# A change to a kernel

A Trainium2 kernel in raw Bass for eight cores. Each change is traced through the code before it is run; then its result is given, and at the end why.

## The inputs

From the reference program:

~~~python
kernel_name = 'mk_seq_preln_d1_jaxref_1024_0ae786'
def setup_inputs(seed: int = 0):
    np.random.seed(seed)
    _w = jnp.asarray
    def _L0_attn_setup():
        import jax, jax.numpy as jnp
        import numpy as np
        DIMS = 1024
        STATE = 2 * DIMS
        EPS = 1e-08
        def _rmsnorm(v, scale):
            d = v.shape[-1]
            n = jnp.sqrt(jnp.sum(v * v, axis=-1, keepdims=True)) * d ** (-0.5)
            return scale * v / (n + EPS)
        key = jax.random.key(seed)
        ks = jax.random.split(key, 5)
        x = jax.random.normal(ks[0], (4, 2048, DIMS), dtype=jnp.float32)
        ls_scale = jnp.ones((DIMS // 2,), dtype=jnp.float32)
        rs_scale = jnp.ones((DIMS // 2,), dtype=jnp.float32)
        split_scale = jnp.full((DIMS,), 0.1, dtype=jnp.float32)
        sk = (1.0 / DIMS) ** 0.5
        Wk = jax.random.uniform(ks[1], (DIMS, STATE), jnp.float32, -sk, sk)
        Wugg = jax.random.uniform(ks[2], (DIMS, 3 * STATE), jnp.float32, -sk, sk)
        so = (1.0 / STATE) ** 0.5
        Wout = jax.random.uniform(ks[3], (STATE, DIMS), jnp.float32, -so, so)
        return {'x': x, 'ls_scale': ls_scale, 'rs_scale': rs_scale, 'split_scale': split_scale, 'Wk': Wk, 'Wugg': Wugg, 'Wout': Wout}
    _L0_attn_in = _L0_attn_setup()
    def _L0_ffn_setup():
        import jax, jax.numpy as jnp
        import numpy as np
        D_MODEL, D_FF, N_EXPERTS, TOP_K = (1024, 4096, 4, 2)
        B, S = (4, 2048)
        key = jax.random.key(seed)
        ks = jax.random.split(key, 7)
        s_r = 1.0 / np.sqrt(D_MODEL)
        s_f = 1.0 / np.sqrt(D_FF)
        return {'x': jax.random.normal(ks[0], (B, S, D_MODEL), dtype=jnp.float32), 'Wr': jax.random.uniform(ks[1], (D_MODEL, N_EXPERTS), jnp.float32, -s_r, s_r), 'br': jnp.zeros((N_EXPERTS,), jnp.float32), 'W1': jax.random.uniform(ks[2], (N_EXPERTS, D_MODEL, D_FF), jnp.float32, -s_r, s_r), 'b1': jax.random.uniform(ks[3], (N_EXPERTS, D_FF), jnp.float32, -s_r, s_r), 'W2': jax.random.uniform(ks[4], (N_EXPERTS, D_FF, D_MODEL), jnp.float32, -s_f, s_f), 'b2': jax.random.uniform(ks[5], (N_EXPERTS, D_MODEL), jnp.float32, -s_f, s_f)}
    _L0_ffn_in = _L0_ffn_setup()
    _d = {
        "L0_attn_x": _L0_attn_in["x"],
        "L0_attn_ls_scale": _L0_attn_in["ls_scale"],
        "L0_attn_rs_scale": _L0_attn_in["rs_scale"],
        "L0_attn_split_scale": _L0_attn_in["split_scale"],
        "L0_attn_Wk": _L0_attn_in["Wk"],
        "L0_attn_Wugg": _L0_attn_in["Wugg"],
        "L0_attn_Wout": _L0_attn_in["Wout"],
        "L0_ffn_Wr": _L0_ffn_in["Wr"],
        "L0_ffn_br": _L0_ffn_in["br"],
        "L0_ffn_W1": _L0_ffn_in["W1"],
        "L0_ffn_b1": _L0_ffn_in["b1"],
        "L0_ffn_W2": _L0_ffn_in["W2"],
        "L0_ffn_b2": _L0_ffn_in["b2"],
    }
    _x0 = _d["L0_attn_x"]
    _d["L0_attn_x"] = jax.random.normal(jax.random.fold_in(jax.random.key(seed), 1), (8, 4096, 1024), dtype=_x0.dtype)
    del _x0
    return _d
~~~

## The kernel

This version passes the check below. Parts that the changes do not touch are left out, as marked.

~~~python
import contextlib
import numpy as np
import concourse.bass as bass
import concourse.mybir as mybir
from concourse.bass_utils import run_bass_kernel_spmd
F32 = mybir.dt.float32
BF16 = mybir.dt.bfloat16
I32 = mybir.dt.int32
AF = mybir.ActivationFunctionType
ALU = mybir.AluOpType
AX = mybir.AxisListType
D = 1024
S = 4096
STN = 2048
DFF = 4096
NE = 4
T = 512
MT = 4
KC = 8
NG = 4
NCH = S // T
NT = S // 128
JF = 32
NFULL = 2 * S // T - NE + 1
NMORE = NE - 1
NB = NFULL + NE + NMORE
CAP = S + T
NSLOT = NE * CAP
PAD = S
R = 13
LN_EPS = 1e-5
RMS_EPS = 1e-8
SEMS = ("l_c l_b1v l_x0 l_x1 l_x2 l_x3 l_x4 l_x5 l_x6 l_x7 l_wa0 l_wa1 l_wa2 l_wa3 l_wx l_wo l_wrb l_tini st_o0 st_o1 st_o2 st_o3 l_om0 l_om1 "
# ... lines 34 to 39 left out
LAG = 5
LATE = 16
FIRST = 3
JPOS = 12
JEXP = 8
def block_order():
    order = [("full", q) for q in range(NFULL - NE)]
    for e in range(NE):
        order += [("end", e), ("full", NFULL - NE + e)]
    return order + [("full", NFULL + q) for q in range(NMORE)]
ORDER = block_order()
NQ = NFULL + NMORE
def entry(b):
    kind, k = ORDER[b]
    return k if kind == "full" else NQ + k
def unit_order():
    units = []
    for g in range(NG):
        if g in (0, NG - 1):
            units += [(g, c, jj) for c in range(NCH) for jj in range(4)]
        else:
            units += [(g, c, jj) for h in range(2) for jj in range(4) for c in range(4 * h, 4 * h + 4)]
    return units
UNITS = unit_order()
NU = len(UNITS)
LAST = {(g, jj): i for i, (g, c, jj) in enumerate(UNITS)}
def tensor_order():
    seq = []
    for i, (g, c, jj) in enumerate(UNITS):
        seq.append(("P", i))
        if g == 0 and c + 1 < NCH:
            seq += [("T", c + 1, f) for f in ((0,), (1,), (2, 3), ())[jj]]
        if i == 30:
            seq.append(("B", 0))
        if g == NG - 1:
            seq += out_order(i - (NU - 32) - LAG)
    for t in range(32 - LAG, NT):
        seq += out_order(t)
    return seq + [("R", NCH - 1)]
def out_order(t):
    if t < 0:
        return []
    return [("O", t)] + ([("R", t // 4 - 1)] if t % 4 == 2 and t >= 4 else [])
def bank_order(seq):
    bank, before, last, n = {}, {}, {}, 0
    for what in seq:
        for w in {"P": range(4), "R": range(1)}.get(what[0], ()):
            key = what + (w,)
            if what[0] == "R":
                b = 5
            else:
                n = (n + 1) % (6 if what[1] < NU - 32 else 5)
                b = n
            bank[key] = b
            before[key] = last.get(b)
            last[b] = key
    return bank, before
SEQ = tensor_order()
BANK, BEFORE = bank_order(SEQ)
class Own:
    def __init__(self, eng, sem):
        self.eng, self.sem, self.n, self.at = eng, sem, {}, None
    def wait(self):
        if self.at is not None:
            self.eng.wait_ge(self.sem[self.at], self.n[self.at])
    def inc(self, instr, name, by=1):
        instr.then_inc(self.sem[name], by)
        self.n[name] = self.n.get(name, 0) + by
        self.at = name
def gate_value(i, w):
    return 3 * i + {0: 1, 2: 2, 3: 3}[w]
def build_program():
    nc = bass.Bass("TRN2", target_bir_lowering=False)
    x_in = nc.dram_tensor("x_in", [S, D], F32, kind="ExternalInput").ap()
    ls_in = nc.dram_tensor("ls_scale", [512], F32, kind="ExternalInput").ap()
    rs_in = nc.dram_tensor("rs_scale", [512], F32, kind="ExternalInput").ap()
    sp_in = nc.dram_tensor("split_scale", [D], F32, kind="ExternalInput").ap()
    wk_in = nc.dram_tensor("Wk", [D, STN], F32, kind="ExternalInput").ap()
    wugg_in = nc.dram_tensor("Wugg", [D, 3 * STN], F32, kind="ExternalInput").ap()
    wout_in = nc.dram_tensor("Wout", [STN, D], F32, kind="ExternalInput").ap()
    wr_in = nc.dram_tensor("Wr", [D, NE], F32, kind="ExternalInput").ap()
    br_in = nc.dram_tensor("br", [NE], F32, kind="ExternalInput").ap()
    w1_in = nc.dram_tensor("W1", [NE, D, DFF], F32, kind="ExternalInput").ap()
    b1_in = nc.dram_tensor("b1", [NE, DFF], F32, kind="ExternalInput").ap()
    w2_in = nc.dram_tensor("W2", [NE, DFF, D], F32, kind="ExternalInput").ap()
    b2_in = nc.dram_tensor("b2", [NE, D], F32, kind="ExternalInput").ap()
    y_out = nc.dram_tensor("y_out", [S, D], F32, kind="ExternalOutput").ap()
    sW1 = nc.dram_tensor("sW1", [NE, 8, 128, KC, 512], BF16, kind="Internal").ap()
    sW2 = nc.dram_tensor("sW2", [NE, 8, 128, 8, 512], BF16, kind="Internal").ap()
    souts = nc.dram_tensor("souts", [NCH, 128, 12, T], BF16, kind="Internal").ap()
    sxn2 = nc.dram_tensor("sxn2", [S, D], BF16, kind="Internal").ap()
    stab = nc.dram_tensor("stab", [NSLOT, 2], I32, kind="Internal").ap()
    x_t = x_in.rearrange("(t p) d -> t p d", p=128)
    y_t = y_out.rearrange("(t p) d -> t p d", p=128)
    xn2_t = sxn2.rearrange("(t p) d -> t p d", p=128)
# ... lines 135 to 139 left out
    with contextlib.ExitStack() as stack:
        E = stack.enter_context
        idb = E(nc.sbuf_tensor("idb", [128, 128], BF16))
        tri = E(nc.sbuf_tensor("tri", [128, 128], BF16))
        ones = E(nc.sbuf_tensor("ones", [128, 128], BF16))
        sc_sb = E(nc.sbuf_tensor("sc_sb", [128, KC], F32))
        cst = E(nc.sbuf_tensor("cst", [128, 2], F32))
        brb = E(nc.sbuf_tensor("brb", [128, NE], F32))
        iuv = E(nc.sbuf_tensor("iuv", [128, NE, NE], I32))
        eoff = E(nc.sbuf_tensor("eoff", [128, 16], F32))
        ids = E(nc.sbuf_tensor("ids", [128, NT], I32))
        hcar = E(nc.sbuf_tensor("hcar", [128, 16], F32))
        bnb = E(nc.sbuf_tensor("bnb", [128, MT, 2, 6], F32))
        mv = E(nc.sbuf_tensor("mv", [128, MT, 2, 2], F32))
        st4 = E(nc.sbuf_tensor("st4", [128, 2, MT], F32))
        tt = E(nc.sbuf_tensor("tt", [128, 12], F32))
        ln = E(nc.sbuf_tensor("ln", [128, 12], F32))
        sq = E(nc.sbuf_tensor("sq", [128, 12], F32))
        g8 = E(nc.sbuf_tensor("g8", [128, MT, 2], F32))
        m1 = E(nc.sbuf_tensor("m1", [128, NT], F32))
        aa = E(nc.sbuf_tensor("aa", [128, NT], F32))
        bb = E(nc.sbuf_tensor("bb", [128, NT], F32))
        nm8 = E(nc.sbuf_tensor("nm8", [128, MT, 2], F32))
        sm = E(nc.sbuf_tensor("sm", [128, NT, 2], F32))
        m2n = E(nc.sbuf_tensor("m2n", [128, NT], F32))
        ssq = E(nc.sbuf_tensor("ssq", [128, NT], F32))
        brd = E(nc.sbuf_tensor("brd", [128, NE], F32))
        lnv2 = E(nc.sbuf_tensor("lnv2", [128, NT], F32))
        r2 = E(nc.sbuf_tensor("r2", [128, NT], F32))
        nb2 = E(nc.sbuf_tensor("nb2", [128, NT], F32))
        lraw = E(nc.sbuf_tensor("lraw", [128, NT, NE], F32))
        lg = E(nc.sbuf_tensor("lg", [128, MT, NE], F32))
        mx = E(nc.sbuf_tensor("mx", [128, MT], F32))
        ex = E(nc.sbuf_tensor("ex", [128, MT, NE], F32))
        gt = E(nc.sbuf_tensor("gt", [128, 2, MT, NE, NE], F32))
        lu = E(nc.sbuf_tensor("lu", [128, 2, NE, NE], F32))
        win = E(nc.sbuf_tensor("win", [128, MT, NE], F32))
        fs = E(nc.sbuf_tensor("fs", [128, 2, MT, NE], F32))
        mkb = E(nc.sbuf_tensor("mkb", [128, MT, NE], BF16))
        cm = E(nc.sbuf_tensor("cm", [128, NE], F32))
        cms = E(nc.sbuf_tensor("cms", [128, NE], F32))
        cmf = E(nc.sbuf_tensor("cmf", [128, NE], BF16))
        wn = E(nc.sbuf_tensor("wn", [128, MT, NE], F32))
        s2 = E(nc.sbuf_tensor("s2", [128, MT], F32))
        slot = E(nc.sbuf_tensor("slot", [128, MT, NE], F32))
        sel = E(nc.sbuf_tensor("sel", [128, 2, MT, NE], F32))
        tabr = E(nc.sbuf_tensor("tabr", [128, 2, 2, MT, 2], I32))
        sidx = E(nc.sbuf_tensor("sidx", [128, 2, 2, MT], I32))
        cmb = E(nc.sbuf_tensor("cmb", [128, NE], BF16))
        cnt = E(nc.sbuf_tensor("cnt", [128, NE], F32))
        p4 = E(nc.sbuf_tensor("p4", [128, MT], F32))
        few = E(nc.sbuf_tensor("few", [128, NE], F32))
        fe = E(nc.sbuf_tensor("fe", [128, 2], F32))
        oh = E(nc.sbuf_tensor("oh", [128, NE], F32))
        kt = E(nc.sbuf_tensor("kt", [128, NE, 8], F32))
        ktg = E(nc.sbuf_tensor("ktg", [128, NE, 8], F32))
        kb = E(nc.sbuf_tensor("kb", [128, NE], F32))
        cb = E(nc.sbuf_tensor("cb", [128, NE], F32))
        bio = E(nc.sbuf_tensor("bio", [128, NQ], F32))
        sch = E(nc.sbuf_tensor("sch", [128, 4, NB], F32))
        pcol = E(nc.sbuf_tensor("pcol", [128, 1], F32))
        schi = E(nc.sbuf_tensor("schi", [128, NQ], I32))
        rem = E(nc.sbuf_tensor("rem", [128, MT, NE], F32))
        dcnt = E(nc.sbuf_tensor("dcnt", [128, NE], F32))
        rti = E(nc.sbuf_tensor("rti", [128, NE + NMORE], I32))
        tix = E(nc.sbuf_tensor("tix", [128, NB, MT], I32))
        b1s = E(nc.sbuf_tensor("b1s", [128, 128], F32))
        b1c = E(nc.sbuf_tensor("b1c", [128, 2, JF], F32))
        tabc = E(nc.sbuf_tensor("tabc", [128, NB, MT, 2], I32))
        phase_a = contextlib.ExitStack()
        A = phase_a.enter_context
        xnT = A(nc.sbuf_tensor("xnT", [128, NCH, KC, T], BF16))
        wa = A(nc.sbuf_tensor("wa", [128, 4, KC, 4, 128], BF16))
        ktile = A(nc.sbuf_tensor("ktile", [128, 2, T + 1], F32))
        ut = A(nc.sbuf_tensor("ut", [128, 2, T], F32))
        hneg = A(nc.sbuf_tensor("hneg", [128, 2, T], F32))
        gob = A(nc.sbuf_tensor("gob", [128, 2, T], BF16))
        ost = A(nc.sbuf_tensor("ost", [128, 4, T], BF16))
        early = contextlib.ExitStack()
        xl = early.enter_context(nc.sbuf_tensor("xl", [128, 8, D], F32))
        xn1 = early.enter_context(nc.sbuf_tensor("xn1", [128, 8, D], BF16))
        idf = early.enter_context(nc.sbuf_tensor("idf", [128, 128], F32))
        b1v = early.enter_context(nc.sbuf_tensor("b1v", [128, 128], F32))
        iii = early.enter_context(nc.sbuf_tensor("iii", [128, 128], I32))
        tini = early.enter_context(nc.sbuf_tensor("tini", [128, NSLOT // 128, 2], I32))
        lsrs = early.enter_context(nc.sbuf_tensor("lsrs", [128, 2, KC], F32))
        early.close()
        late = contextlib.ExitStack()
        wout = late.enter_context(nc.sbuf_tensor("wout", [128, 16, D], BF16))
        wrd = late.enter_context(nc.sbuf_tensor("wrd", [128, NE - 1, D], F32))
        xr = late.enter_context(nc.sbuf_tensor("xr", [128, MT, D], F32))
        om0 = late.enter_context(nc.sbuf_tensor("om0", [128, 16, T], BF16))
        hi = late.enter_context(nc.sbuf_tensor("hi", [128, 2, D], BF16))
        junk = late.enter_context(nc.sbuf_tensor("junk", [128, D], BF16))
        junk2 = late.enter_context(nc.sbuf_tensor("junk2", [128, D], BF16))
        late.close()
        phase_a.close()
        acc = E(nc.sbuf_tensor("acc", [128, MT, D], F32))
        xg = E(nc.sbuf_tensor("xg", [128, MT, D], BF16))
        xT = E(nc.sbuf_tensor("xT", [128, KC, T], BF16))
        ring_x = E(nc.sbuf_tensor("ring_x", [128, 4, 4096], BF16))
        ring_a = E(nc.sbuf_tensor("ring_a", [128, 4, 4096], BF16))
        b2b = E(nc.sbuf_tensor("b2b", [128, 2, D], F32))
        ring_s = E(nc.sbuf_tensor("ring_s", [128, 5136], BF16))
        h1 = E(nc.sbuf_tensor("h1", [128, JF, T], BF16))
        ring_w = E(nc.sbuf_tensor("ring_w", [128, 6144], BF16))
        yg = E(nc.sbuf_tensor("yg", [128, MT, D], F32))
        ring_o = E(nc.sbuf_tensor("ring_o", [128, 2, 4096], BF16))
        ring_j = E(nc.sbuf_tensor("ring_j", [128, 4096], BF16))
        ring = ([ring_x[:, i, :] for i in range(4)] + [ring_a[:, i, :] for i in range(4)]
                + [ring_s[:, 0:4096], ring_o[:, 0, :], ring_o[:, 1, :], ring_w[:, 0:4096], ring_j[:]])
        pb = [E(nc.psum_tensor(f"pb{i}", [128, 512], F32)) for i in range(8)]
        pbb = [pb[i][:].bitcast(BF16) for i in range(8)]
        sem = {n: E(nc.semaphore(n)) for n in SEMS}
        om1 = xnT[:, 0:2].rearrange("p c k t -> p (c k) t")
        wax = om0[:].rearrange("p k t -> p (k t)").rearrange("p (s k w c) -> p s k w c", s=2, w=4, c=128)
        def om(c, k):
            return om0[:, k, :] if c % 2 == 0 else om1[:, (k + 4) % 16, :]
        def weights(g, c, jj):
            if g == 1 and jj < 2:
                return wax[:, jj]
            if (g, c, jj) == (NG - 1, 0, 3):
                return wax[:, 0]
            return wa[:, jj]
        wrraw = xr[:].rearrange("p m d -> p (m d)").rearrange("p (d e) -> p d e", e=NE)
        def conv(gp, k):
            e, i = k // 16, k % 16
            if i < 8:
                gp.dma_start(out=sW1[e, i], in_=w1_p[e][:, :, i * 512:(i + 1) * 512]).then_inc(sem[f"cv{e}"], 16)
            else:
                h, g = (i - 8) // 4, (i - 8) % 4
                gp.dma_start(out=sW2[e, i - 8], in_=w2_p[e, h, g]).then_inc(sem[f"cv{e}"], 16)
        def sync_program(sp):
            def load_x(t):
                if t >= 8:
                    sp.wait_ge(sem["a_x1"], t - 7)
                    if t < 12:
                        sp.wait_ge(sem["v_x1"], t - 7)
                sp.dma_start(out=xl[:, t % 8, :], in_=x_t[t]).then_inc(sem[f"l_x{t % 8}"], 16)
# ... lines 279 to 295 left out
            def load_wr():
                sp.wait_ge(sem["a_x1"], NT)
                sp.wait_ge(sem["p_t1"], 4 * NCH)
                sp.wait_ge(sem["l_tini"], 16)
                sp.wait_ge(sem["p_b1"], 1)
                sp.dma_start(out=xr[:].rearrange("p m d -> p (m d)"),
                             in_=wr_in.rearrange("d e -> (d e)")[None, :].broadcast_to([128, D * NE])
                             ).then_inc(sem["l_wrb"], 16)
            def store_outs(i):
                g, c, jj = UNITS[i]
                sp.wait_ge(sem["v_o"], i + 1)
                sp.dma_start(out=souts[c][:, 4 * g + jj, :], in_=ost[:, i % 4, :]).then_inc(sem[f"st_o{i % 4}"], 16)
            def load_om(c):
                if c == 0:
                    sp.wait_ge(sem["p_a"], 4 * (NU - 28))
                elif c == 1:
                    sp.wait_ge(sem["p_a"], 4 * (NU - 24))
                else:
                    sp.wait_ge(sem["p_o"], 4 * (c - 1))
                for k in range(4):
                    sp.wait_ge(sem[f"st_o{k}"], 16 * (NU - 32) // 4)
                for k in (0, 4, 8):
                    sp.dma_start(out=om0[:, k:k + 4, :] if c % 2 == 0 else om1[:, k + 4:k + 8, :],
                                 in_=souts[c][:, k:k + 4, :]).then_inc(sem[f"l_om{c % 2}"], 16)
            for i, (g, c, jj) in enumerate(UNITS):
# ... lines 321 to 326 left out
                if g < NG - 1:
                    store_outs(i)
            for c in range(NCH):
                load_om(c)
            sp.wait_ge(sem["v_first"], 1)
            sp.wait_ge(sem["a_b1"], 1)
            sp.wait_ge(sem["v_o"], NU)
            def load_biases(b, e):
                sp.dma_start(out=b1c[:, b % 2, :], in_=b1s[:, e * JF:(e + 1) * JF]).then_inc(sem["l_b1"], 16)
                sp.dma_start(out=b2b[:, b % 2, :],
                             in_=b2_in[e][None, :].broadcast_to([128, D])).then_inc(sem["l_b2"], 16)
            def load_piece(b, i, e):
                n = 16 * b + i
                if n >= R:
                    wait_piece_used(sp, n - R)
                elif n < 8:
                    sp.wait_ge(sem["p_a"], 4 * NU)
                elif n == 9:
                    sp.wait_ge(sem["p_o"], 4 * (NCH - 1))
                elif n == 11:
                    sp.wait_ge(sem["v_dot"], NT)
                elif n == 12:
                    sp.wait_ge(sem["a_hi"], NT)
                    for k in range(2):
                        sp.wait_ge(sem[f"st_h{k}"], 16 * NT // 2)
                src = sW1[e, i] if i < 8 else sW2[e, i - 8]
                sp.dma_start(out=ring[n % R], in_=src.rearrange("p k c -> p (k c)")
# ... lines 354 to 367 left out
            def expert_weights(b, e):
                sp.wait_ge(sem[f"cv{e}"], 16 * 16)
                load_biases(b, e)
                for i in range(16):
                    load_piece(b, i, e)
            each_block(sp, block_weights)
        def each_block(eng, body):
            body(0)
            eng.wait_ge(sem["v_sched"], 1)
            used = [eng.alloc_register(f"{eng.engine.name}_used{k}") for k in range(NMORE)]
            for k in range(NMORE):
                eng.reg_load(used[k], rti[0:1, NE + k:NE + k + 1])
            for b in range(1, NB - NMORE):
                body(b)
            more_blocks(eng, body, used)
        def more_blocks(eng, body, used):
            b = NB - len(used)
            with eng.If_ne(used[0], 0):
                body(b)
                if len(used) > 1:
                    more_blocks(eng, body, used[1:])
        def wait_piece_used(eng, n):
            b, i = n // 16, n % 16
            if i < 8:
                eng.wait_ge(sem["p_1"], JF * b + 4 * i + 4)
            else:
                h, g = (i - 8) // 4, (i - 8) % 4
                if g < 3:
                    eng.wait_ge(sem["p_2p"], 6 * b + 3 * h + g + 1)
                else:
                    eng.wait_ge(sem["p_2"], 8 * b + 4 * h + 4)
        def gpsimd_program(gp):
# ... lines 400 to 415 left out
            def load_wa(g, jj, to, s):
                j = 4 * g + jj
                col = slice(j * 128, (j + 1) * 128)
                gp.dma_start(out=to[:, :, 0, :], in_=wugg_p[:, :, 1, col]).then_inc(s, 16)
                gp.dma_start(out=to[:, :, 1, :], in_=wugg_p[:, :, 0, col]).then_inc(s, 16)
                gp.dma_start(out=to[:, :, 2, :], in_=wk_p[:, :, col]).then_inc(s, 16)
                gp.dma_start(out=to[:, :, 3, :], in_=wugg_p[:, :, 2, col]).then_inc(s, 16)
            def load_group(g, jj):
                load_wa(g, jj, weights(g, 1, jj), sem[f"l_wa{jj}"])
            def scatter_table(c):
                gp.wait_ge(sem["v_tab"], c + 1)
                if c == 0:
                    gp.wait_ge(sem["l_tini"], 16)
                for k in range(2):
                    for m in range(MT):
                        gp.indirect_dma_start(
                            out=stab, out_offset=bass.IndirectOffsetOnAxis(ap=sidx[:, c % 2, k, m:m + 1], axis=0),
                            in_=tabr[:, c % 2, k, m, :], in_offset=None,
                            bounds_check=slot_end, oob_is_err=False).then_inc(sem[f"st_t{c % 2}"], 16)
# ... lines 435 to 439 left out
            for i, (g, c, jj) in enumerate(UNITS):
# ... lines 441 to 452 left out
                if i in (52, 60, 68, 76):
# ... lines 454 to 456 left out
                    gp.dma_start(out=wout[:, 4 * k:4 * k + 4, :],
                                 in_=wout_p[:, 4 * k:4 * k + 4, :]).then_inc(sem["l_wo"], 16)
                if i >= 2 and i % 2 == 0 and n_conv < 64 - LATE:
                    gp.wait_ge(sem["p_a"], 4 * (i + 1))
                    conv(gp, n_conv)
                    n_conv += 1
            def load_xr(t):
                if t == 0:
                    gp.wait_ge(sem["v_wr"], 1)
                if t >= 4:
                    gp.wait_ge(sem[f"st_y{t % 4}"], 16 * (t // 4))
                    gp.wait_ge(sem["v_dot"], t - 3)
                    gp.wait_ge(sem["a_hi"], t - 3)
                gp.dma_start(out=xr[:, t % 4, :], in_=x_t[t]).then_inc(sem[f"l_xr{t % 4}"], 16)
            def store_y(t):
                gp.wait_ge(sem["v_add"], t + 1)
                gp.dma_start(out=y_t[t], in_=xr[:, t % 4, :]).then_inc(sem[f"st_y{t % 4}"], 16)
            def store_hi(t):
                gp.wait_ge(sem["a_hi"], t + 1)
                gp.dma_start(out=xn2_t[t], in_=hi[:, t % 2, :]).then_inc(sem[f"st_h{t % 2}"], 16)
            def gather_tab(b):
                if b == 0:
                    gp.wait_ge(sem["v_first"], 1)
                    for i in range(2):
                        gp.wait_ge(sem[f"st_t{i}"], 16 * 8 * (FIRST + 1) // 2)
                if b == 1:
                    gp.wait_ge(sem["v_sched"], 1)
                    for i in range(2):
                        gp.wait_ge(sem[f"st_t{i}"], 16 * 8 * NCH // 2)
                for m in range(MT):
                    gp.indirect_dma_start(
                        out=tabc[:, b, m, :], out_offset=None, in_=stab,
                        in_offset=bass.IndirectOffsetOnAxis(ap=tix[:, entry(b), m:m + 1], axis=0),
                        bounds_check=slot_end, oob_is_err=False).then_inc(sem[f"l_id{b % 2}"], 16)
            def gather_x(b):
                if b == 0:
                    gp.wait_ge(sem["p_a"], 4 * (NU - 32 + 4 * 3))
                    for i in range(2):
                        gp.wait_ge(sem[f"st_h{i}"], 16 * 2 * (FIRST + 1))
                else:
                    gp.wait_ge(sem["p_x"], 4 * b)
                if b == 1:
                    for i in range(2):
                        gp.wait_ge(sem[f"st_h{i}"], 16 * NT // 2)
                gp.wait_ge(sem[f"l_id{b % 2}"], 64 * (b // 2 + 1))
                rows, end = (sxn2, row_end) if b > 0 else (sxn2[0:T * (FIRST + 1)], first_end)
                for m in range(MT):
                    gp.indirect_dma_start(
                        out=xg[:, m, :], out_offset=None, in_=rows,
                        in_offset=bass.IndirectOffsetOnAxis(ap=tabc[:, b, m, 0:1], axis=0),
                        bounds_check=end, oob_is_err=False).then_inc(sem["l_xg"], 16)
            for t in range(3):
                load_xr(t)
            for t in range(NT):
                if t >= 1:
                    store_hi(t - 1)
                if t + 3 < NT:
                    load_xr(t + 3)
                store_y(t)
                if t % 4 == 3 and t >= 4:
                    scatter_table(t // 4 - 1)
                if t == 4 * (FIRST + 2) + 4:
                    gather_tab(0)
                if t == 4 * (FIRST + 2) + 5:
                    gather_x(0)
            store_hi(NT - 1)
            def gather_y(b):
                for m in range(MT):
                    gp.indirect_dma_start(
                        out=yg[:, m, :], out_offset=None, in_=y_out,
                        in_offset=bass.IndirectOffsetOnAxis(ap=tabc[:, b, m, 0:1], axis=0),
                        bounds_check=row_end, oob_is_err=False).then_inc(sem["l_yg"], 16)
            def scatter_y(b):
                kind, k = ORDER[b]
                if kind == "end":
                    gp.wait_ge(sem["v_y"], MT * (k + 1))
                else:
                    gp.wait_ge(sem["v_ev"], 8 * b + 8)
                for m in range(MT):
                    gp.indirect_dma_start(
                        out=y_out, out_offset=bass.IndirectOffsetOnAxis(ap=tabc[:, b, m, 0:1], axis=0),
                        in_=acc[:, m, :], in_offset=None,
                        bounds_check=row_end, oob_is_err=False).then_inc(sem["st_sc"], 16)
                gp.wait_ge(sem["st_sc"], 64 * (b + 1))
            for i in range(4):
                gp.wait_ge(sem[f"st_y{i}"], 16 * NT // 4)
            gp.wait_ge(sem["v_dot"], NT)
            gather_y(0)
            scatter_table(NCH - 1)
            gather_tab(1)
            gather_x(1)
            def block_rows(b):
                if b >= 1:
                    gather_y(b)
                if b + 2 < NB:
                    gather_tab(b + 2)
                if b < LATE // 4:
                    for k in range(4):
                        conv(gp, 64 - LATE + 4 * b + k)
                if b + 2 < NB:
                    gather_x(b + 2)
                scatter_y(b)
                gp.wait_ge(sem["l_xg"], 64 * min(b + 3, NB))
            each_block(gp, block_rows)
        def vector_program(dv):
            own = Own(dv, sem)
            def op(instr, name="v_own"):
                own.inc(instr, name)
                own.wait()
# ... lines 566 to 579 left out
            def set_scales():
                dv.wait_ge(sem["l_c"], 64)
                op(dv.tensor_sub(brd[:], brb[:], brb[:, 0:1].broadcast_to([128, NE])))
                op(dv.tensor_mul(sc_sb[:], lsrs[:, 0, :], lsrs[:, 1, :]), "v_set")
            def apply1_right(m):
                op(dv.tensor_scalar(xn1[:, m, 512:1024], xl[:, m, 512:1024], g8[:, m, 1:2], nm8[:, m, 1:2],
                                    ALU.mult, ALU.add), "v_x1")
            def evict_x1_odd(f):
                dv.wait_ge(sem["p_t1"], f + 1)
                for k in range(2):
                    kc = 2 * f + k
                    op(dv.tensor_scalar(xnT[:, 0, kc, :], pbb[6 + f % 2][:, k * 512:(k + 1) * 512],
                                        sc_sb[:, kc:kc + 1], None, ALU.mult), "v_f")
            def ln1_stats(c, m):
                t = 4 * c + m
                dv.wait_ge(sem[f"l_x{t % 8}"], 16 * (t // 8 + 1))
                for h in range(2):
                    op(dv.bn_stats(bnb[:, m, h, :], xl[:, t % 8, h * 512:(h + 1) * 512]))
                for h in range(2):
                    op(dv.bn_aggr(mv[:, m, h, :], bnb[:, m, h, :]))
            def ln1_var(c):
                q = slice(4 * c, 4 * c + 4)
                t8 = tt[:, 0:8].rearrange("p (m h) -> p m h", h=2)
                if c >= 1:
                    dv.wait_ge(sem["a_r1"], c)
                op(dv.tensor_add(st4[:, 0, :], mv[:, :, 0, 0], mv[:, :, 1, 0]))
                op(dv.tensor_single_scalar(m1[:, q], st4[:, 0, :], 0.5, ALU.mult))
                op(dv.tensor_sub(st4[:, 1, :], mv[:, :, 0, 0], m1[:, q]))
                op(dv.tensor_mul(st4[:, 1, :], st4[:, 1, :], st4[:, 1, :]))
                for h in range(2):
                    op(dv.tensor_add(t8[:, :, h], mv[:, :, h, 1], st4[:, 1, :]))
                op(dv.tensor_add(tt[:, 8:12], t8[:, :, 0], t8[:, :, 1]), "v_st")
# ... lines 612 to 629 left out
            def scan(i):
                g, c, jj = UNITS[i]
                b = i % 2
                dv.wait_ge(sem["p_a"], 4 * i + 2)
                dv.wait_ge(sem["a_g"], gate_value(i, 0))
                op(dv.tensor_mul(ut[:, b, :], pb[BANK["P", i, 1]][:, 0:512], ut[:, b, :]), "v_u")
                dv.wait_ge(sem["a_g"], gate_value(i, 2))
                op(dv.scalar_tensor_tensor(ut[:, b, :], ktile[:, b, 1:T + 1], 1.0, ut[:, b, :],
                                           ALU.subtract, ALU.mult))
                h0 = hcar[:, 0:1] if c == 0 else hcar[:, 1 + jj:2 + jj]
                op(dv.tensor_tensor_scan(hneg[:, b, :], ktile[:, b, 0:T], ut[:, b, :], h0, ALU.mult, ALU.add))
                op(dv.tensor_mul(hcar[:, 1 + jj:2 + jj], hneg[:, b, T - 1:T], ktile[:, b, T:T + 1]))
                dv.wait_ge(sem["a_g"], gate_value(i, 3))
                to = ost[:, i % 4, :]
                if g == NG - 1:
                    to = om(c, 12 + jj)
                    if jj == 0:
                        if c >= 2:
                            dv.wait_ge(sem["p_o"], 4 * (c - 1))
                        else:
                            dv.wait_ge(sem["p_a"], 4 * (NU - 32 + 4 * c))
                elif i >= 4:
                    dv.wait_ge(sem[f"st_o{i % 4}"], 16 * (i // 4))
                op(dv.scalar_tensor_tensor(to, hneg[:, b, :], -1.0, gob[:, b, :], ALU.mult, ALU.mult),
                   "v_o")
            def router_weights():
                dv.wait_ge(sem["l_wrb"], 16)
                for e in range(1, NE):
                    op(dv.tensor_sub(wrd[:, e - 1, :], wrraw[:, :, e], wrraw[:, :, 0]),
                       "v_wr" if e == NE - 1 else "v_own")
            def ln2_sums(t):
                m = t % 4
                dv.wait_ge(sem["a_base"], t + 1)
                dv.wait_ge(sem["p_o"], t + 1)
                for h in range(2):
                    op(dv.scalar_tensor_tensor(xr[:, m, h * 512:(h + 1) * 512], pb[6 + h][:, 0:512], 1.0,
                                               xr[:, m, h * 512:(h + 1) * 512], ALU.mult, ALU.add,
                                               accum_out=sm[:, t, h:h + 1]), "v_add" if h == 1 else "v_own")
                op(dv.tensor_scalar(m2n[:, t:t + 1], sm[:, t, 0:1], sm[:, t, 1:2], -1.0 / D, ALU.add, ALU.mult),
                   "v_m2")
            def ln2_dots(t):
                for e in range(1, NE):
                    op(dv.scalar_tensor_tensor(junk[:], xr[:, t % 4, :], m2n[:, t:t + 1], wrd[:, e - 1, :],
                                               ALU.add, ALU.mult, accum_out=lraw[:, t, e:e + 1]),
                       "v_dot" if e == NE - 1 else "v_own")
# ... lines 675 to 717 left out
            def first_block(bank):
                op(dv.tensor_single_scalar(few[:], bank[:, 16:20], float(T), ALU.is_lt))
                op(dv.scalar_tensor_tensor(fe[:, 0:1], few[:, 1:2], 1.0, few[:, 0:1], ALU.add, ALU.mult))
                op(dv.tensor_copy(schi[:, 0:1], fe[:, 0:1]))
                op(dv.tensor_single_scalar(fe[:, 1:2], fe[:, 0:1], float(CAP), ALU.mult))
                op(dv.tensor_scalar(tix[:, 0, :], p4[:], fe[:, 1:2], None, ALU.add), "v_first")
                op(dv.tensor_scalar(oh[:], bio[:, 1:1 + NE], fe[:, 0:1], None, ALU.is_equal))
# ... lines 725 to 727 left out
                op(dv.tensor_copy(cnt[:], pb[BANK["R", NCH - 1, 0]][:, 16:20]), "v_n")
# ... lines 729 to 772 left out
            def out_rows(t):
                ln2_sums(t)
                ln2_dots(t)
                if t >= 4 and t % 4 == 0:
                    route_masks(t // 4 - 1)
                if t >= 4 and t % 4 == 3:
                    route_rows(t // 4 - 1)
# ... lines 780 to 791 left out
            def evict_x(b):
                base = 4 - 4 * (b % 2) if b > 0 else 0
                for f in range(4):
                    dv.wait_ge(sem["p_x"], 4 * b + f + 1)
                    op(dv.tensor_copy(xT[:, 2 * f:2 * f + 2, :],
                                      pbb[base + f][:, 0:1024].rearrange("p (k t) -> p k t", k=2)), "v_xT")
            for t in range(NT - LAG, NT):
                out_rows(t)
                if t == NT - 4:
                    dv.wait_ge(sem["p_a"], 4 * NU)
                    evict_x(0)
            route_masks(NCH - 1)
# ... lines 804 to 816 left out
                    dv.wait_ge(sem["l_yg"], 64 * (b + 1))
# ... lines 818 to 830 left out
                    dv.wait_ge(sem["l_yg"], 64 * (b + 1))
# ... lines 832 to 834 left out
        def scalar_program(ac):
            own = Own(ac, sem)
            def op(instr, name="a_own", by=1):
                own.inc(instr, name, by)
                own.wait()
            def ln1_roots(c):
                ac.wait_ge(sem["v_st"], c + 1)
                if c >= 1:
                    ac.wait_ge(sem["v_g8"], c)
                op(ac.activation(ln[:, 0:8], tt[:, 0:8], AF.Ln))
                op(ac.activation(ln[:, 8:12], tt[:, 8:12], AF.Ln, scale=0.5, bias=cst[:, 0:1]))
                op(ac.activation(sq[:, 0:8], ln[:, 0:8], AF.Exp, scale=0.5))
                op(ac.activation(sq[:, 8:12], ln[:, 8:12], AF.Exp, scale=-0.5), "a_r1")
            def evict_x1(c, f):
                ac.wait_ge(sem["p_t1"], 4 * c + f + 1)
                ac.wait_ge(sem["v_set"], 10)
                for k in range(2):
                    kc = 2 * f + k
                    op(ac.activation(xnT[:, c, kc, :], pbb[6 + f % 2][:, k * 512:(k + 1) * 512],
                                     AF.Copy, scale=sc_sb[:, kc:kc + 1]), "a_f", 1 if c > 0 else 2)
            def apply1(c, m):
                ac.wait_ge(sem["v_g8"], c + 1)
                if c >= 2:
                    ac.wait_ge(sem["p_t1"], 4 * (c - 1))
                t = 4 * c + m
                for h in range(2 if c > 0 else 1):
                    op(ac.activation(xn1[:, t % 8, h * 512:(h + 1) * 512], xl[:, t % 8, h * 512:(h + 1) * 512],
                                     AF.Identity, bias=nm8[:, m, h:h + 1], scale=g8[:, m, h:h + 1]),
                       "a_x1" if h == 1 or c == 0 else "a_own")
            def gates(i):
                b = i % 2
                if i == 0:
                    ac.wait_ge(sem["v_set"], 9)
                if i >= 2:
                    ac.wait_ge(sem["v_o"], i - 1)
                for w in (0, 2, 3):
                    ac.wait_ge(sem["p_a"], 4 * i + w + 1)
                    dst = {0: ut[:, b, :], 2: ktile[:, b, 1:T + 1], 3: gob[:, b, :]}[w]
                    op(ac.activation(dst, pb[BANK["P", i, w]][:, 0:512], AF.Sigmoid), "a_g")
            def residual(t):
                ac.wait_ge(sem[f"l_xr{t % 4}"], 16 * (t // 4 + 1))
                op(ac.activation(xr[:, t % 4, :], xr[:, t % 4, :], AF.Identity,
                                 bias=bb[:, t:t + 1], scale=aa[:, t:t + 1]), "a_base")
            def norm2(t):
                ac.wait_ge(sem["v_m2"], t + 1)
                op(ac.activation(junk2[:], xr[:, t % 4, :], AF.Square, bias=m2n[:, t:t + 1],
                                 accum_out=ssq[:, t:t + 1]))
                op(ac.activation(lnv2[:, t:t + 1], ssq[:, t:t + 1], AF.Ln, scale=1.0 / D, bias=cst[:, 0:1]))
                op(ac.activation(r2[:, t:t + 1], lnv2[:, t:t + 1], AF.Exp, scale=-0.5), "a_r2")
                op(ac.activation(nb2[:, t:t + 1], m2n[:, t:t + 1], AF.Copy, scale=r2[:, t:t + 1]))
                if t >= 2:
                    ac.wait_ge(sem[f"st_h{t % 2}"], 16 * (t // 2))
                op(ac.activation(hi[:, t % 2, :], xr[:, t % 4, :], AF.Identity,
                                 bias=nb2[:, t:t + 1], scale=r2[:, t:t + 1]), "a_hi")
            def exps(c):
                ac.wait_ge(sem["v_mx"], c + 1)
                op(ac.activation(ex[:], ex[:], AF.Exp), "a_ex")
            for c in range(2):
# ... lines 893 to 898 left out
            def out_rows(t):
                if t + 1 < NT:
                    residual(t + 1)
                if t >= 1:
                    norm2(t - 1)
                if t >= 4 and t % 4 == 1:
                    exps(t // 4 - 1)
# ... lines 906 to 926 left out
            def block_gelus(b):
                base = 4 * (b % 2)
                ac.wait_ge(sem["l_b1"], 16 * (b + 1))
                if b == 0:
                    ac.wait_ge(sem["p_o"], NT)
                for j in range(JF):
                    if b == 0 and j == JEXP:
                        exps(NCH - 1)
                    ac.wait_ge(sem["p_1"], JF * b + j + 1)
                    ac.activation(h1[:, j, :], pb[base + j % 4][:, 0:512], AF.Gelu,
                                  bias=b1c[:, b % 2, j:j + 1]).then_inc(sem["a_ge"], 1)
            each_block(ac, block_gelus)
        def tensor_program(pe):
# ... lines 940 to 956 left out
            def wait_bank(*use):
                was = BEFORE[use]
                if was is None:
                    return
                if was[0] == "R":
                    pe.wait_ge(sem["v_tab"], was[1] + 1)
                elif was[2] == 1:
                    pe.wait_ge(sem["v_u"], was[1] + 1)
                else:
                    pe.wait_ge(sem["a_g"], gate_value(was[1], was[2]))
            def projections(i):
                g, c, jj = UNITS[i]
# ... lines 969 to 975 left out
                for w in range(4):
                    wait_bank("P", i, w)
                    for kc in range(KC):
                        mm = pe.matmul(pb[BANK["P", i, w]][:, 0:512], lhsT=weights(g, c, jj)[:, kc, w, :], rhs=xnT[:, c, kc, :],
                                       start=(kc == 0), stop=(kc == KC - 1))
                    mm.then_inc(sem["p_a"], 1)
            def out_projection(t):
                c, m = t // MT, t % MT
                if m == 0:
                    pe.wait_ge(sem[f"l_om{c % 2}"], 48 * (c // 2 + 1))
                    pe.wait_ge(sem["v_o"], NU - 32 + 4 * (c + 1))
                if t == 0:
                    pe.wait_ge(sem["a_b1"], 1)
                    pe.wait_ge(sem["l_wo"], 64)
                if t >= 1:
                    pe.wait_ge(sem["v_add"], t)
                for k in range(16):
                    for h in range(2):
                        i = pe.matmul(pb[6 + h][:, 0:512], lhsT=om(c, k)[:, m * 128:(m + 1) * 128],
                                      rhs=wout[:, k, h * 512:(h + 1) * 512], start=(k == 0), stop=(k == 15))
                i.then_inc(sem["p_o"], 1)
            def positions(c):
                bank = pb[BANK["R", c, 0]]
                wait_bank("R", c, 0)
                pe.wait_ge(sem["v_mk"], c + 1)
                pe.matmul(bank[:, 0:16], lhsT=tri[:], rhs=mkb[:].rearrange("p m e -> p (m e)"), start=True, stop=False)
                for m in range(MT - 1):
                    pe.matmul(bank[:, NE * (m + 1):16], lhsT=ones[:],
                              rhs=mkb[:, m:m + 1, :].broadcast_to([128, MT - 1 - m, NE]), start=False, stop=False)
                i = pe.matmul(bank[:, 0:16], lhsT=ones[:], rhs=cmb[:].unsqueeze(1).broadcast_to([128, MT, NE]),
                              start=False, stop=True)
                if c == FIRST + 1:
                    i = pe.matmul(bank[:, 16:20], lhsT=ones[:], rhs=cmb[:], start=True, stop=True)
                if c == NCH - 1:
                    i = pe.matmul(bank[:, 16:20], lhsT=ones[:], rhs=cmf[:], start=True, stop=True)
                i.then_inc(sem["p_pos"], 1)
            def transposes2(b):
                base = 4 - 4 * (b % 2) if b > 0 else 0
                if b == 0:
                    pe.wait_ge(sem["a_g"], 3 * NU)
                    pe.wait_ge(sem["v_u"], NU)
                pe.wait_ge(sem["l_xg"], 64 * (b + 1))
                for f in range(4):
# ... lines 1019 to 1027 left out
            for what in SEQ:
# ... lines 1029 to 1036 left out
                elif what[0] == "B":
                    pe.wait_ge(sem["l_b1v"], 16)
                    pe.wait_ge(sem["a_f"], 8 * NCH)
                    pe.transpose(pb[6][:, 0:128], b1v[:], idf[:]).then_inc(sem["p_b1"], 1)
                elif what[1] < NCH - 1:
                    positions(what[1])
            def landed(n):
                pe.wait_ge(sem[f"l_r{n % R}"], 16 * (n // R + 1))
            def expert_block(b, r):
                base = 4 * (b % 2)
                oth = 4 - base
                for j in range(JF):
# ... lines 1049 to 1055 left out
                    for kc in range(KC):
                        col = kc * 512 + (j % 4) * 128
                        i = pe.matmul(pb[base + j % 4][:, 0:r * 128], lhsT=ring[n % R][:, col:col + 128],
                                      rhs=xT[:, kc, 0:r * 128], start=(kc == 0), stop=(kc == KC - 1))
                    i.then_inc(sem["p_1"], 1)
                if b == 0:
                    pe.wait_ge(sem["v_add"], NT)
                    pe.wait_ge(sem["v_tab"], NCH)
                    pe.wait_ge(sem["v_sched"], 1)
                if b >= 1:
# ... lines 1066 to 1094 left out
            def block_tiles(b):
                kind, k = ORDER[b]
                if b >= 1:
                    pe.wait_ge(sem["v_ev"], 8 * (b - 1) + 4)
                pe.wait_ge(sem["v_xT"], 4 * (b + 1))
                if b == 1:
                    for e in range(NE):
                        pe.reg_load(ends[e], rti[0:1, e:e + 1])
                if kind == "full":
                    expert_block(b, MT)
                else:
                    end_block(b, ends[k])
# ... lines 1107 to 1128 left out
_CACHE = {}
def _get_program():
    if "nc" not in _CACHE:
        _CACHE["nc"] = build_program()
    return _CACHE["nc"]
def kernel(L0_attn_x, L0_attn_ls_scale, L0_attn_rs_scale, L0_attn_split_scale,
# ... lines 1135 to 1137 left out
    B = x.shape[0]
# ... lines 1139 to 1157 left out
~~~

## The check

Each version is built for the chip and then run in the instruction-level simulator with its race detector on. The run must end, and the outputs must be finite and agree with the reference within bounds. A version can fail by a data race, a semaphore race, a deadlock, NaN or inf, wrong values, a read of memory that it has not written, or a refusal by the build. The simulator fills memory that was never written with NaN and refuses most reads of bytes that still belong to an earlier tile.

## Change 1, to the kernel above

~~~diff
--- before.py
+++ after.py
@@ -75,18 +75,20 @@
             seq += out_order(i - (NU - 32) - LAG)
     for t in range(32 - LAG, NT):
         seq += out_order(t)
-    return seq + [("R", NCH - 1)]
+    return seq + [("R", NCH - 2), ("R", NCH - 1)]
 def out_order(t):
     if t < 0:
         return []
-    return [("O", t)] + ([("R", t // 4 - 1)] if t % 4 == 2 and t >= 4 else [])
+    return [("O", t)] + ([("R", t // 4 - 1)] if t % 4 == 2 and 4 <= t < NT - 2 else [])
+def out_bank(t):
+    return 4 if t in (NT - 3, NT - 1) else 6
 def bank_order(seq):
     bank, before, last, n = {}, {}, {}, 0
     for what in seq:
         for w in {"P": range(4), "R": range(1)}.get(what[0], ()):
             key = what + (w,)
             if what[0] == "R":
-                b = 5
+                b = 6 if what[1] == NCH - 2 else 5
             else:
                 n = (n + 1) % (6 if what[1] < NU - 32 else 5)
                 b = n
@@ -339,13 +341,15 @@
                 n = 16 * b + i
                 if n >= R:
                     wait_piece_used(sp, n - R)
-                elif n < 8:
+                elif n < 2:
                     sp.wait_ge(sem["p_a"], 4 * NU)
-                elif n == 9:
-                    sp.wait_ge(sem["p_o"], 4 * (NCH - 1))
-                elif n == 11:
+                elif n < 7:
+                    sp.wait_ge(sem["p_o"], NT - 6 + n)
+                else:
+                    sp.wait_ge(sem["p_1"], 4 * (n - 6))
+                if n == 11:
                     sp.wait_ge(sem["v_dot"], NT)
-                elif n == 12:
+                if n == 12:
                     sp.wait_ge(sem["a_hi"], NT)
                     for k in range(2):
                         sp.wait_ge(sem[f"st_h{k}"], 16 * NT // 2)
@@ -468,12 +472,6 @@
                     gp.wait_ge(sem["v_dot"], t - 3)
                     gp.wait_ge(sem["a_hi"], t - 3)
                 gp.dma_start(out=xr[:, t % 4, :], in_=x_t[t]).then_inc(sem[f"l_xr{t % 4}"], 16)
-            def store_y(t):
-                gp.wait_ge(sem["v_add"], t + 1)
-                gp.dma_start(out=y_t[t], in_=xr[:, t % 4, :]).then_inc(sem[f"st_y{t % 4}"], 16)
-            def store_hi(t):
-                gp.wait_ge(sem["a_hi"], t + 1)
-                gp.dma_start(out=xn2_t[t], in_=hi[:, t % 2, :]).then_inc(sem[f"st_h{t % 2}"], 16)
             def gather_tab(b):
                 if b == 0:
                     gp.wait_ge(sem["v_first"], 1)
@@ -508,18 +506,15 @@
             for t in range(3):
                 load_xr(t)
             for t in range(NT):
-                if t >= 1:
-                    store_hi(t - 1)
                 if t + 3 < NT:
                     load_xr(t + 3)
-                store_y(t)
-                if t % 4 == 3 and t >= 4:
-                    scatter_table(t // 4 - 1)
-                if t == 4 * (FIRST + 2) + 4:
+                if t == 4 * (FIRST + 3):
                     gather_tab(0)
-                if t == 4 * (FIRST + 2) + 5:
+                if t % 4 == 0 and t >= 8:
+                    scatter_table(t // 4 - 2)
+                if t == 4 * (FIRST + 3) + 1:
                     gather_x(0)
-            store_hi(NT - 1)
+            scatter_table(NCH - 2)
             def gather_y(b):
                 for m in range(MT):
                     gp.indirect_dma_start(
@@ -541,6 +536,7 @@
             for i in range(4):
                 gp.wait_ge(sem[f"st_y{i}"], 16 * NT // 4)
             gp.wait_ge(sem["v_dot"], NT)
+            gp.wait_ge(sem["a_hi"], NT)
             gather_y(0)
             scatter_table(NCH - 1)
             gather_tab(1)
@@ -662,7 +658,7 @@
                 dv.wait_ge(sem["a_base"], t + 1)
                 dv.wait_ge(sem["p_o"], t + 1)
                 for h in range(2):
-                    op(dv.scalar_tensor_tensor(xr[:, m, h * 512:(h + 1) * 512], pb[6 + h][:, 0:512], 1.0,
+                    op(dv.scalar_tensor_tensor(xr[:, m, h * 512:(h + 1) * 512], pb[out_bank(t) + h][:, 0:512], 1.0,
                                                xr[:, m, h * 512:(h + 1) * 512], ALU.mult, ALU.add,
                                                accum_out=sm[:, t, h:h + 1]), "v_add" if h == 1 else "v_own")
                 op(dv.tensor_scalar(m2n[:, t:t + 1], sm[:, t, 0:1], sm[:, t, 1:2], -1.0 / D, ALU.add, ALU.mult),
@@ -877,6 +873,7 @@
                                  bias=bb[:, t:t + 1], scale=aa[:, t:t + 1]), "a_base")
             def norm2(t):
                 ac.wait_ge(sem["v_m2"], t + 1)
+                ac.dma_start(out=y_t[t], in_=xr[:, t % 4, :]).then_inc(sem[f"st_y{t % 4}"], 16)
                 op(ac.activation(junk2[:], xr[:, t % 4, :], AF.Square, bias=m2n[:, t:t + 1],
                                  accum_out=ssq[:, t:t + 1]))
                 op(ac.activation(lnv2[:, t:t + 1], ssq[:, t:t + 1], AF.Ln, scale=1.0 / D, bias=cst[:, 0:1]))
@@ -886,6 +883,7 @@
                     ac.wait_ge(sem[f"st_h{t % 2}"], 16 * (t // 2))
                 op(ac.activation(hi[:, t % 2, :], xr[:, t % 4, :], AF.Identity,
                                  bias=nb2[:, t:t + 1], scale=r2[:, t:t + 1]), "a_hi")
+                ac.dma_start(out=xn2_t[t], in_=hi[:, t % 2, :]).then_inc(sem[f"st_h{t % 2}"], 16)
             def exps(c):
                 ac.wait_ge(sem["v_mx"], c + 1)
                 op(ac.activation(ex[:], ex[:], AF.Exp), "a_ex")
@@ -987,16 +985,24 @@
                 if t == 0:
                     pe.wait_ge(sem["a_b1"], 1)
                     pe.wait_ge(sem["l_wo"], 64)
-                if t >= 1:
+                if t == NT - 3:
+                    pe.wait_ge(sem["a_g"], 3 * NU)
+                    pe.wait_ge(sem["v_u"], NU)
+                    pe.wait_ge(sem["v_tab"], NCH - 2)
+                elif t >= NT - 2:
+                    pe.wait_ge(sem["v_add"], t - 1)
+                elif t >= 1:
                     pe.wait_ge(sem["v_add"], t)
                 for k in range(16):
                     for h in range(2):
-                        i = pe.matmul(pb[6 + h][:, 0:512], lhsT=om(c, k)[:, m * 128:(m + 1) * 128],
+                        i = pe.matmul(pb[out_bank(t) + h][:, 0:512], lhsT=om(c, k)[:, m * 128:(m + 1) * 128],
                                       rhs=wout[:, k, h * 512:(h + 1) * 512], start=(k == 0), stop=(k == 15))
                 i.then_inc(sem["p_o"], 1)
             def positions(c):
                 bank = pb[BANK["R", c, 0]]
                 wait_bank("R", c, 0)
+                if c >= NCH - 2:
+                    pe.wait_ge(sem["v_add"], NT - (NCH - 1 - c))
                 pe.wait_ge(sem["v_mk"], c + 1)
                 pe.matmul(bank[:, 0:16], lhsT=tri[:], rhs=mkb[:].rearrange("p m e -> p (m e)"), start=True, stop=False)
                 for m in range(MT - 1):
~~~

### Trace

1. Hunks in order.
 - `tensor_order`/`out_order`: R6 moves from behind O30 to the end, giving O29, O30, O31, R6, R7.
 - `out_bank`: O29 and O31 use banks 4 and 5, other rows 6 and 7. `bank_order`: R6 goes to bank 6.
 - `load_piece`: new waits for n = 0..12 on `p_a`, `p_o`, `p_1`.
 - gpsimd: `store_y` and `store_hi` removed; `gather_tab(0)`, `gather_x(0)` and `scatter_table` re-timed; `a_hi` wait added before `gather_y(0)`.
 - `ln2_sums`: reads `out_bank(t) + h`.
 - `norm2`: ScalarE queue now stores `y_t[t]` (`st_y`) and `xn2_t[t]` (`st_h`).
 - `out_projection`: new waits for t = 29, 30, 31. `positions`: `v_add` wait for c = 6, 7.

2. Bank bookkeeping. NT = 32, NCH = 8, NU = 128. P units from i = 96 take banks 0..4, earlier ones 0..5; none takes 6. So `BEFORE["R",6,0]` is None and `wait_bank` waits for nothing. Is R6 in bank 6 then unordered? `positions(6)` adds `v_add >= 31`. The last reader of bank 6 is `ln2_sums(30)`, whose second half raises `v_add` to 31 after its first half was waited for. That orders it. R7 in bank 5 has R5 before it (`v_tab >= 6`), and `v_add >= 32` covers row 31's read of banks 4 and 5.

3. O29 writes banks 4 and 5. Bank 4 held P tiles: `a_g >= 384` and `v_u >= 128` cover all four w of every unit. Bank 5 held R5: `v_tab >= 6` means chunks 0..5 are done with it, the same signal that `wait_bank` uses. O30 waits `v_add >= 29`: bank 6/7's previous row is 28. O31 waits `v_add >= 30`: bank 4/5's previous row is 29. Row 28 takes the old `v_add >= 28`. VectorE reads 4/5 while TensorE writes 6/7, then the reverse, so no pair shares a bank; the Trainium skill makes same-bank access by two engines an error, and none occurs.

4. Can O29's `v_tab >= 6` hang? VectorE raises it in `out_rows(27)` through `route_rows(5)`, which needs O27 and R5, both ahead of O29 in SEQ. VectorE then does row 28, `evict_x(0)`, row 29. `evict_x(0)` needs `p_x`. The call site of `transposes2(0)` is left out; before the change O30 waited for `v_add >= 30`, which comes after `evict_x(0)`, so the transposes stand before O30. R6 stood behind O30 in that order, so its move cannot shift them. The new O30 and O31 waits are no stronger.

5. R6 after O31. VectorE at row 31 runs `ln2_sums(31)`, `ln2_dots(31)`, then `route_rows(6)`, needing R6. TensorE's R6 needs `v_add >= 31` and `v_mk >= 7`, from rows 30 and 28. No cycle. The SEQ loop runs `positions` only under `what[1] < NCH - 1`, so R7 is issued elsewhere; its call site in `expert_block` is left out, but `v_add >= 32` needs only O31, already issued. The first half of the second GEMM of block 0 uses banks 4..7 after `v_add >= 32` and `v_tab >= 8`, covering R6's new bank too.

6. Does the reader of R6 know bank 6? `route_rows` is left out; the printed reader takes `pb[BANK["R", NCH - 1, 0]]`, through the same table. Nothing printed contradicts it.

7. Piece overlays. Phase A offsets: xnT 0..65536, wa to 98304, then ktile..ost, wout, wrd, xr, om0, hi with junk. `ring_x` covers xnT chunks 4..7, `ring_a` covers wa, n = 8 covers hneg, gob and part of ost, n = 9 and 10 cover om0, 11 wrd, 12 hi/junk. The sync queue's waits accumulate. n = 0 waits `p_a >= 512`, so xnT and wa are free. n = 2..6 wait `p_o` 28..32, so om0's old need of 28 is met long before n = 9. n = 8 keeps the earlier `v_o >= NU`, and `load_om` waited for the ost stores. n = 11 and 12 keep their waits as separate `if`s; n >= 13 takes the first branch.

8. Can `p_1` gating hang? n = 7..12 wait 4, 8, 12, 16, 20, 24. `p_1 >= 24` needs pieces 0..5, loaded without any `p_1` wait. Piece 7 is first read at j = 28, and its load needs only piece 0 used. n = 13 then waits `p_1 >= 4`. All om loads and block 0's biases precede the pieces, so SEQ needs nothing queued behind these waits.

9. Removed stores and their waits. `store_y` waited `v_add >= t+1`; the ScalarE DMA follows `v_m2 >= t+1`, issued on VectorE after it waited out `v_add`. `store_hi` waited `a_hi >= t+1`; the new DMA follows `op(...)`, which ends in `own.wait()` on that increment, so the data has landed rather than merely been issued. Both go DRAM-ward from SBUF on the Activation queue, which the Trainium skill lists as an HWDGE issuer. No cast: fp32 to fp32, BF16 to BF16.

10. Buffer reuse. xr slot: `load_xr(4)` waits `st_y0 >= 16`, row 0's store; `load_xr(31)` waits `st_y3 >= 112`, seven stores up to row 27. hi slot: `norm2(2)` waits `st_h0 >= 16`; `norm2(31)` waits `st_h1 >= 240`. Each slot has at most one store in flight per semaphore, so counts cannot be mixed. Totals stay 128 for `st_y` and 256 for `st_h`, as the final waits ask.

11. ScalarE cycle? `residual(t+1)` needs `load_xr(t+1)`: `st_y` of row t-3, `a_hi >= t-2`, `v_dot >= t-2`. `norm2(t-3)` ran two trips earlier. Closed.

12. gpsimd. Scatters 0..5 run at t = 8, 12, .., 28, and 6 after the loop. At t = 28 `load_xr(31)` goes first, then `scatter_table(5)` waits `v_tab >= 6`, from row 27, already loaded. At t = 24 `gather_tab(0)` waits 256 on both `st_t`: scatters 0 and 2 give 2 × 128, 1 and 3 likewise, all issued by t = 20. Scatter 4 now follows this gather unfenced; does it write slots being read? Earlier it preceded the gather, equally unfenced, and the gather takes the first T slots of an expert chosen by `few` as already holding T from chunks 0..3; chunk 4's rows land after those. `gather_x(0)` still needs `st_h >= 128` per parity, rows 0..15, and reads `sxn2[0:2048]`, disjoint from later stores.

13. `gather_y(0)` overwrites xr through yg. Last readers of xr: dots (`v_dot >= 32`), stores (`st_y` totals) and `norm2` (the re-added `a_hi >= 32`). The lost wait from `store_hi(31)` is thereby restored.

14. Weighing. No printed line leaves a fault. The riskiest new access is O29 writing banks 4 and 5, closed by `pe.wait_ge(sem["v_tab"], NCH - 2)` with the `a_g`/`v_u` waits; next is R6 in bank 6, closed by its `v_add` wait. Residual risk sits in left-out `route_rows` and the SEQ loop. The forecast is a pass.

Verdict before the run: it passes the check (chance of passing: 85 in 100).

### Result

The version passed the check. It also gave the right result on a Trainium2 chip.

## Why change 1 passed

A near version failed with a data race:

~~~text
RaceCondition: Single-core race (core 0)
WRITE(yg) without proper synchronization with prior op READ(xr) which is Activation instruction #799, but this WRITE is only synchronized with Activation instructions through #792. The current op is SDMA packets on SWDGE queue 0 (qPoolDynamic) engines 0,1,2,3,4,5,6,7,8,9,10,11,12,13,14,15 (#219 on engine 0).
Prior Instruction I-10685 : ACT Activation out=[dt.bfloat16@hi_set+1024:[[2048, 128], [1, 1024]]] in=[dt.float32@xr_set+3072:[[4096, 128], [1, 1024]], dt.float32@nb2_set+31:[[32, 128], [1, 1]], dt.float32@r2_set+31:[[32, 128], [1, 1]], 0] func=ActivationFunctionType.Identity  update:S[a_hi]++1
[cut]
~~~

From that version to this one:

~~~diff
--- before.py
+++ after.py
@@ -537,4 +537,5 @@
                 gp.wait_ge(sem[f"st_y{i}"], 16 * NT // 4)
             gp.wait_ge(sem["v_dot"], NT)
+            gp.wait_ge(sem["a_hi"], NT)
             gather_y(0)
             scatter_table(NCH - 1)
~~~

The easiest place to break was the reuse of `xr` by `yg`, which overlay the same bytes. Removing `store_hi` from the gpsimd queue also removed `gp.wait_ge(sem["a_hi"], t + 1)`, whose last trip held `gather_y(0)` until `norm2(31)` had finished. The new `gp.wait_ge(sem["a_hi"], NT)` restores it.

The near version lacks only that line. Its message names a READ of `xr_set+3072`, slot 3, with `nb2_set+31` and `r2_set+31`. That is row 31's Identity into `hi`, which increments `a_hi`, and the WRITE of `yg` is unordered with it.

The remaining waits cannot replace it. `st_y3` belongs to the y store, which `norm2` now issues before its activations, so its completion shows nothing about the later Identity. `v_dot` counts VectorE only. The message agrees: synchronized "only … through #792", while the read is #799.

The deciding rule is visible in the code and confirmed by the message: a DMA that overwrites a buffer read by an engine's instructions must be synchronized with that engine through its last read of the buffer. The other new risks are closed by printed waits: `v_tab`, `a_g` and `v_u` before row 29 writes banks 4 and 5, and `v_add` before R6 writes bank 6.

The trace in hindsight. The forecast was right. Step 13 decided the case: it lists the last readers of `xr` and names the wait lost with `store_hi(31)` and restored by the `a_hi` line, exactly what the near version's race shows. Step 14 ranked row 29's banks as riskiest instead; step 3 closes those with printed waits, and step 2 closes the bank of R6. No step that the verdict rests on is false, but two lists are loose. Step 1 gives new waits for n = 0..12, while n = 0 and 1 keep their old `p_a` wait. Step 7 leaves out that n = 8 also covers the last bytes of `ut`, which the same `v_o >= NU` wait frees. Recounted: `a_g` 384, `v_u` 128, `p_o` 28 to 32, `p_1` 4 to 24, `st_y` 128, `st_h` 256 and 240, `st_t` 256. Step 4 inferred the place of `transposes2(0)`, step 5 leaned on left-out parts of `expert_block`, step 6 on `route_rows`, and step 12 on how the first block is chosen. The passing run settles those doubts for the simulator, and the chip run gave the right result.

To carry over. When a store moves to another engine's queue, list every wait that went with it and check each later overwrite of an overlaid buffer on the old queue. A store issued before its engine's last read of the buffer cannot stand for that read.
